# A change to a kernel

A Trainium2 kernel in raw Bass. Each change is traced through the code before it is run; then its result is given, and at the end why.

## The inputs

From the reference program:

~~~python
kernel_name = 'mk_conv_attn_hybrid_d4_conv_nchw512_r4_017889'
~~~

The reference program's inputs, by name, type and shape:

~~~text
x: float32 [8, 128, 16, 16]
L0_conv_Wq: float32 [16, 128]
L0_conv_bq: float32 [16]
L0_conv_Wk: float32 [16, 128]
L0_conv_bk: float32 [16]
L0_conv_Wv: float32 [128, 128]
L0_conv_bv: float32 [128]
L0_conv_gamma: float32 [1]
L0_conv_Wf: float32 [128, 128]
L0_conv_bn_w: float32 [128]
L0_conv_bn_b: float32 [128]
L0_conv_bn_mean: float32 [128]
L0_conv_bn_var: float32 [128]
L1_conv_Wq: float32 [64, 128]
L1_conv_bq: float32 [64]
L1_conv_Wk: float32 [64, 128]
L1_conv_bk: float32 [64]
L1_conv_Wv: float32 [128, 128]
L1_conv_bv: float32 [128]
L1_conv_Ws: float32 [16, 128]
L1_conv_bs: float32 [16]
L1_conv_We: float32 [16, 128]
L1_conv_be: float32 [16]
L2_attn_Wq: float32 [128, 128]
L2_attn_bq: float32 [128]
L2_attn_Wk: float32 [128, 128]
L2_attn_bk: float32 [128]
L2_attn_Wv: float32 [128, 128]
L2_attn_bv: float32 [128]
L2_attn_Wo: float32 [128, 128]
L2_attn_bo: float32 [128]
L2_ffn_gate_w: float32 [128, 8]
L2_ffn_gate_b: float32 [8]
L2_ffn_w1: float32 [8, 128, 512]
L2_ffn_b1: float32 [8, 512]
L2_ffn_w2: float32 [8, 512, 128]
L2_ffn_b2: float32 [8, 128]
L3_attn_Wq: float32 [128, 128]
L3_attn_Wkv: float32 [128, 256]
L3_attn_Wo: float32 [128, 128]
L3_attn_bo: float32 [128]
L3_ffn_router_w: float32 [128, 8]
L3_ffn_w1: float32 [8, 128, 256]
L3_ffn_w2: float32 [8, 256, 128]
L3_ffn_w3: float32 [8, 128, 256]
~~~

## The kernel

This version passes the check below. Parts that the changes do not touch are left out, as marked.

~~~python
from contextlib import ExitStack
import numpy as np
import concourse.bass as bass
from concourse import mybir
F32 = mybir.dt.float32
F32R = mybir.dt.float32r
BF16 = mybir.dt.bfloat16
ALU = mybir.AluOpType
ACT = mybir.ActivationFunctionType
AX = mybir.AxisListType
P = 128
B = 8
N = 256
S = N // P
T = B * N
H, DH = 8, 16
KD = 16
QK1 = 64
E = 8
TOPK = 2
F2 = 512
F3 = 256
CH = 512
NCH = T // CH
BLK = B * P
BN_EPS = 1e-5
LN_EPS = 1e-5
PACK = [
    ("Wq0", KD), ("Wk0", KD), ("Wv0", P), ("Wf0", P), ("W1", 2 * QK1 + P + KD), ("We1", KD),
# ... lines 30 to 36 stand in the diff
]
AT = {}
# ... lines 39 to 43 left out
class Chain:
    def __init__(self, engine, sem):
        self.engine, self.sem, self.base, self.n, self.total = engine, sem, None, 0, 0
    def done(self, ins):
        ins.then_inc(self.sem, 1)
        self.n += 1
        return ins
    def wait(self):
        if self.base is None:
            self.engine.wait_ge(self.sem, self.total + self.n)
        else:
            self.engine.wait_ge(self.sem, self.base + self.n)
    def loop(self, i, per):
        self.total += self.n
        self.base, self.n, self.per = i * per + self.total, 0, per
    def end(self, times):
        assert self.n == self.per, (self.n, self.per)
        self.total += times * self.per
        self.base, self.n = None, 0
def build(nc, a, out):
    ctx = ExitStack()
    with ctx:
        def sb(name, shape, dt=F32):
            return ctx.enter_context(nc.sbuf_tensor(name, shape, dt))
        def sem(name):
            return ctx.enter_context(nc.semaphore(name))
        ps = ctx.enter_context(nc.psum_tensor("ps", [P, 8, CH], F32))
# ... lines 71 to 73 left out
        def wc(name, lo=0, hi=None, rows=P):
            x, y = AT[name]
            return w[0:rows, x + lo:(y if hi is None else x + hi)]
# ... lines 77 to 81 left out
        var = sb("var", [P, B])
        rstd = sb("rstd", [P, B])
        xc = sb("xc", [P, B, P])
        sq = sb("sq", [P, B, P])
        lnT = sb("lnT", [P, BLK])
        xH = sb("xH", [P, T], F32R)
        xL = sb("xL", [P, T], F32R)
        acc = sb("acc", [P, T])
        gd = nc.dram_tensor("gates_scratch", [2, E, T], F32, kind="Internal").ap()
# ... lines 91 to 94 left out
        def own(name, shape, dt=F32):
            return room.enter_context(nc.sbuf_tensor(name, shape, dt))
        s_w, s_x, s_id = sem("packed_loaded"), sem("x_loaded"), sem("identb_ready")
        s_set_pe, s_set_v, s_set_p = sem("setup_pe"), sem("setup_dve"), sem("setup_pool")
# ... lines 99 to 105 stand in the diff
        q0 = own("q0", [KD, CH])
        k0 = own("k0", [KD, CH])
# ... lines 108 to 124 left out
        m = {n: sem("l01_" + n) for n in names}
        block = room.enter_context(nc.Block())
        chv, chp = Chain(None, dve_s), Chain(None, pool_s)
# ... lines 128 to 134 stand in the diff
            chp.done(pool.memset(halfs[:], -0.5))
            pool.wait_ge(s_w, 16)
            chp.done(pool.tensor_scalar(bn_s[:], wc("bn_var"), BN_EPS, None, ALU.add))
            chp.wait()
# ... lines 139 to 149 stand in the diff
                        return wc(name, i * P, (i + 1) * P).rearrange("p (h d) -> p h d", h=H)[:, None].to_broadcast([P, B, H, DH])
                    def angle(name):
# ... lines 152 to 156 left out
                    chp.wait()
                    chp.done(pool.tensor_tensor(o, o, r, ALU.add))
                    chp.wait()
                chp.done(pool.tensor_copy(dst[:, :, 2 * P:], wc(plain, 2 * P, 3 * P)[:, None].to_broadcast([P, B, P])))
            chp.wait()
            pool.memset(acc[:], 0.0).then_inc(s_rot, 1)
        @block.tensor
        def _(pe):
            pe.wait_ge(s_w, 16)
            pe.matmul(ps[:, 0, 0:P], wc("Wv0"), wc("Wf0"), start=True, stop=True)
# ... lines 167 to 173 stand in the diff
                    vt = pe.matmul(ps[:, 2, i * P:(i + 1) * P], xs[:, i * P:(i + 1) * P], gM[:], start=True, stop=True)
                vt.then_inc(m["vtp"], 1)
# ... lines 176 to 196 left out
                f.then_inc(m["fp"], 1)
# ... lines 198 to 201 left out
                pe.matmul(ps[0:KD, 5, :], wc("We1"), x1[:], start=True, stop=True).then_inc(m["kep"], 1)
# ... lines 203 to 221 left out
        def _(act):
            act.wait_ge(s_set_v, 3)
            act.preload_act_table(ACT.Exp)
            with act.Fori(0, 4) as j:
                act.wait_ge(m["vtp"], j + 1)
                act.activation(vT0[:], ps[:, 2, :].rearrange("p (a b) -> p a b", a=4), ACT.Copy).then_inc(m["vt0"], 1)
                act.wait_ge(m["nm"], j + 1)
                for i in range(4):
                    act.activation(A0[:, i, :], ps[:, 3 + i // 2, (i % 2) * N:(i % 2 + 1) * N], ACT.Exp,
                                   bias=nm0[:, i:i + 1], accum_out=sm0[:, i:i + 1]).then_inc(m["ex"], 1)
                act.wait_ge(m["atp"], 2 * j + 1)
                act.activation(AT0[:, 0:2, :], ps[:, 5, :].rearrange("p (a b) -> p a b", a=2), ACT.Copy).then_inc(m["at0a"], 1)
                act.wait_ge(m["fp"], j + 1)
                act.activation(x1[:], ps[:, 0, :], ACT.Relu, bias=bn_t[:], scale=bn_s[:]).then_inc(m["x1"], 1)
                act.wait_ge(m["kep"], j + 1)
                act.activation(ke1[:], ps[0:KD, 5, :], ACT.Identity, bias=wc("be1", rows=KD)).then_inc(m["ke"], 1)
                act.wait_ge(m["z"], j + 1)
                act.activation(g1[:], g1[:], ACT.Exp, scale=-1.0 / QK1).then_inc(m["ez"], 1)
                act.wait_ge(m["nm1"], j + 1)
                for b in range(2):
                    act.activation(a1[:, b, :], ps[:, 6, b * KD:(b + 1) * KD], ACT.Exp, bias=nm1[:, b:b + 1],
                                   accum_out=sm1[:, b:b + 1]).then_inc(m["ex1"], 1)
        @block.vector
        def _(dve):
# ... lines 246 to 249 left out
            dve.tensor_scalar(gM[:], ps[:, 0, 0:P], wc("gamma"), None, ALU.mult).then_inc(s_set_v, 1)
            dve.tensor_scalar(bn_t[:], ps[:, 0, P:P + 1], wc("gamma"), wc("bn_mean"), ALU.mult, ALU.subtract).then_inc(s_set_v, 1)
# ... lines 252 to 254 left out
            with dve.Fori(0, 4) as j:
                chv.loop(j, 5)
                dve.wait_ge(m["qkp"], j + 1)
                dve.tensor_scalar(q0[:], ps[0:KD, 0, :], wc("bq0", rows=KD), None, ALU.add).then_inc(m["qk0"], 1)
                dve.tensor_scalar(k0[:], ps[0:KD, 1, :], wc("bk0", rows=KD), None, ALU.add).then_inc(m["qk0"], 1)
# ... lines 260 to 269 left out
                dve.tensor_tensor(pr1[:], ps[:, 1:5, 0:272], wc("bias1")[:, None].to_broadcast([P, 4, 272]), ALU.add).then_inc(m["pr"], 1)
# ... lines 271 to 273 left out
                dve.tensor_reduce(g1[:], qk1[:], AX.X, ALU.add).then_inc(m["z"], 1)
# ... lines 275 to 279 left out
                dve.tensor_tensor(vd1[:], pr1[:, :, 2 * QK1:2 * QK1 + P], g1[:, :, None].to_broadcast([P, 4, P]), ALU.mult).then_inc(m["vd"], 1)
# ... lines 281 to 286 left out
                dve.tensor_tensor(a1[:], a1[:], sm1[:, :, None].to_broadcast([P, 2, KD]), ALU.mult).then_inc(m["a1"], 1)
                dve.wait_ge(m["a1p"], j + 1)
                dve.tensor_copy(aT1[:], ps[0:KD, 7, 0:2 * P].rearrange("p (b c) -> p b c", b=2)).then_inc(m["aT1"], 1)
                dve.wait_ge(m["tp"], j + 1)
# ... lines 291 to 297 left out
        mx2 = own("mx2", [P, B, H])
        o2 = own("o2", [P, B, P])
# ... lines 300 to 323 stand in the diff
        @block2.gpsimd
# ... lines 325 to 341 stand in the diff
                act.wait_ge(m2["ep"], s + 1)
                act.activation(sc2[:], sc2[:], ACT.Exp).then_inc(m2["e"], 1)
                act.wait_ge(m2["otp"], s + 1)
# ... lines 345 to 351 stand in the diff
                e.then_inc(m2["ltp"], 1)
                pe.wait_ge(m2["lt"], s + 1)
                pe.wait_ge(s_rot, 1)
                for g in range(2):
                    pe.wait_ge(m2["qkv"], 2 * s + g)
                    for b in range(4):
                        i = 4 * g + b
                        e = pe.matmul(ps[:, 4 + b, 0:3 * P], lnT[:, i * P:(i + 1) * P], wb2[:, i, :], start=True, stop=True)
                    e.then_inc(m2["qp"], 1)
                pe.wait_ge(m2["on"], s + 1)
                for b in range(B):
                    e = pe.transpose(ps[:, b // 4, (b % 4) * P:(b % 4 + 1) * P], o2[:, b, :], ident)
                e.then_inc(m2["otp"], 1)
                pe.wait_ge(m2["ot"], s + 1)
                for b in range(B):
                    e = pe.matmul(ps[:, 2 + b // 4, (b % 4) * P:(b % 4 + 1) * P], oT2[:, b * P:(b + 1) * P], wc("Wo2"),
                                  start=True, stop=True)
                e.then_inc(m2["op"], 1)
                pe.wait_ge(m2["done"], s + 1)
# ... lines 371 to 378 stand in the diff
                    dve.tensor_tensor(qkv[:, 4 * g:4 * g + 4, :], ps[:, 4:8, 0:3 * P], bb2[:, 4 * g:4 * g + 4, :],
                                      ALU.add).then_inc(m2["qkv"], 1)
# ... lines 381 to 388 left out
                dve.tensor_tensor(sc2[:], sc2[:], mx2[:, :, None].to_broadcast([P, B, B, H]), ALU.subtract).then_inc(m2["ep"], 1)
# ... lines 390 to 399 left out
                    chv.wait()
                dve.tensor_tensor(o2[:].rearrange("p b (h d) -> p b h d", h=H), o2[:].rearrange("p b (h d) -> p b h d", h=H),
# ... lines 402 to 414 stand in the diff
            gmx = own(f"gmx_{layer}", [P, B])
# ... lines 416 to 432 stand in the diff
            blk = room.enter_context(nc.Block())
# ... lines 434 to 453 stand in the diff
                        sp.dma_start(out.rearrange("b c n -> c b n")[:, 2 * c:2 * c + 2, :],
                                     acc[:, c * CH:(c + 1) * CH].rearrange("c (b n) -> c b n", b=2)).then_inc(fin["st"], 16)
                    sp.wait_ge(fin["st"], 16 * NCH)
# ... lines 457 to 507 stand in the diff
                    x.then_inc(gs["ltp"], 1)
                    pe.wait_ge(gs["lt"], s + 1 + gi)
# ... lines 510 to 513 left out
                    for b in range(B):
                        x = pe.transpose(ps[0:E, 3 + b // 4, (b % 4) * P:(b % 4 + 1) * P], lg[:, b, :], ident)
# ... lines 516 to 555 stand in the diff
                        x.then_inc(fin["tp"], 1)
# ... lines 557 to 564 stand in the diff
                    chv.done(dve.tensor_copy(gate_feature_major(xH, s), lnv))
                    chv.wait()
                    dve.tensor_tensor(gate_feature_major(xL, s), lnv, gate_feature_major(xH, s).bitcast(F32), ALU.subtract).then_inc(gs["xl"], 1)
# ... lines 568 to 576 left out
                    dve.tensor_tensor(lg[:], lg[:], gmx[:, :, None].to_broadcast([P, B, E]), ALU.subtract).then_inc(gs["ep"], 1)
# ... lines 578 to 598 left out
                    else:
# ... lines 600 to 604 left out
                        chv.wait()
                        dve.tensor_tensor(lg[:], lg[:], gmx[:, :, None].to_broadcast([P, B, E]), ALU.mult).then_inc(gs["g"], 1)
# ... lines 607 to 652 stand in the diff
        experts(0, a["ex2"], 1, F2, "gate2", "gateb2")
        room.close()
# ... lines 655 to 659 left out
        xsH, xsL = own("xsH", [P, N], F32R), own("xsL", [P, N], F32R)
        q3H, q3L = own("q3H", [P, 2, N], F32R), own("q3L", [P, 2, N], F32R)
        k3H, k3S = own("k3H", [P, 2, N], F32R), own("k3S", [P, 2, N], F32R)
        v3r = own("v3r", [P, S, P])
        vp3 = own("vp3", [P, S, H, 3, DH], BF16)
# ... lines 665 to 672 left out
        m3 = {n: sem("at3_" + n) for n in
              ("wl ltp lt xl xs qp kp vp qh ql kh ks vb vr v2 v sp sb sub ex p tp pt op o otp ot fp done tbo").split()}
        block4 = room.enter_context(nc.Block())
# ... lines 676 to 708 stand in the diff
            with act.Fori(0, B) as b:
                act.wait_ge(m3["qp"], b + 1)
                act.activation(q3H[:], ps[:, 0, :].rearrange("p (g n) -> p g n", g=2), ACT.Copy, scale=DH ** -0.5).then_inc(m3["qh"], 1)
                act.wait_ge(m3["kp"], b + 1)
# ... lines 713 to 718 stand in the diff
                                   ACT.Copy).then_inc(m3["sb"], 1)
                rounded(0)
                for g in range(4):
                    if g + 1 < 4:
                        rounded(g + 1)
                    act.wait_ge(m3["sub"], (b * 4 + g + 1) * 4)
                    if g >= 2:
                        act.wait_ge(m3["tp"], b * H + 2 * g - 2)
                    for i in range(4):
                        act.activation(p3[:, g % 2, i, :], s3[:, g % 2, i, :], ACT.Exp,
# ... lines 729 to 735 stand in the diff
                x.then_inc(m3["ltp"], 1)
# ... lines 737 to 743 stand in the diff
                        o = ps[:, bank, g * N:(g + 1) * N]
                        pe.matmul(o, wh[:, g * P:(g + 1) * P], xsH[:], start=True, stop=False)
# ... lines 746 to 753 left out
                x.then_inc(m3["vp"], 1)
                def scores(g):
# ... lines 756 to 762 left out
                    x.then_inc(m3["sp"], 1)
                pe.wait_ge(m3["ql"], b + 1)
                pe.wait_ge(m3["ks"], b + 1)
# ... lines 766 to 772 stand in the diff
                        pe.wait_ge(m3["p"], (b * 4 + g + 1) * 4)
                    if h >= 2:
                        pe.wait_ge(m3["pt"], b * H + h - 1)
# ... lines 776 to 779 left out
                    x.then_inc(m3["tp"], 1)
                    if h % 2 == 0 and g + 2 < 4:
                        scores(g + 2)
                    pe.wait_ge(m3["pt"], b * H + h + 1)
# ... lines 784 to 796 left out
                x.then_inc(m3["fp"], 1)
        @block4.vector
        def _(dve):
            chv.engine = dve
            for name, wh, wl in (("Wq3", wq3H, wq3L), ("Wk3", wk3H, wk3L), ("Wv3", wv3H, wv3L)):
                chv.done(dve.tensor_copy(wh[:], wc(name)))
                chv.wait()
                dve.tensor_tensor(wl[:], wc(name), wh[:].bitcast(F32), ALU.subtract).then_inc(m3["wl"], 1)
            chv.done(dve.tensor_copy(wo3[:, 0], wc("Wo3")))
            chv.wait()
            chv.done(dve.tensor_tensor(wtmp[:], wc("Wo3"), wo3[:, 0], ALU.subtract))
            chv.wait()
# ... lines 809 to 823 stand in the diff
                dve.scalar_tensor_tensor(q3L[:], ps[:, 0, :].rearrange("p (g n) -> p g n", g=2), DH ** -0.5,
                                         q3H[:].bitcast(F32), ALU.mult, ALU.subtract).then_inc(m3["ql"], 1)
                dve.wait_ge(m3["kh"], b + 1)
                dve.scalar_tensor_tensor(k3S[:], k3H[:].bitcast(F32), wc("kmask"), ps[:, 1, :].rearrange("p (g n) -> p g n", g=2),
                                         ALU.mult, ALU.add).then_inc(m3["ks"], 1)
                dve.wait_ge(m3["vb"], b + 1)
                dve.tensor_tensor(v3r[:].rearrange("p s (h d) -> p s h d", h=H), vbank().rearrange("p s (h d) -> p s h d", h=H),
                                  vp3[:, :, :, 0, :], ALU.subtract).then_inc(m3["vr"], 1)
                def centre(g):
# ... lines 833 to 835 left out
                    for i in range(4):
                        dve.tensor_scalar(s3[:, g % 2, i, :], s3[:, g % 2, i, :], mx3[:, g, i:i + 1], None,
                                          ALU.subtract).then_inc(m3["sub"], 1)
                def normalise(g):
                    dve.wait_ge(m3["ex"], (b * 4 + g + 1) * 4)
# ... lines 841 to 844 left out
                    for i in range(4):
                        dve.tensor_scalar(p3[:, g % 2, i, :], p3[:, g % 2, i, :], sm3[:, g, i:i + 1], None,
                                          ALU.mult).then_inc(m3["p"], 1)
                def evacuate(h):
                    dve.wait_ge(m3["tp"], b * H + h + 1)
                    if h >= 2:
                        dve.wait_ge(m3["op"], b * H + h - 1)
                    dve.tensor_copy(pT3[:, h % 2], psb(h % 2)[:, 0:2 * N].rearrange("p (k n) -> p k n", k=2)).then_inc(m3["pt"], 1)
# ... lines 853 to 862 left out
                with nc.allow_low_precision(reason="the reference's output here is bfloat16; the sum itself is float32"):
                    dve.tensor_reduce(o3b[:].rearrange("p s (h d) -> p s h d", h=H),
                                           ps[:, 6:8, 0:384].rearrange("p s (h a d) -> p s h d a", h=H, a=3), AX.X, ALU.add).then_inc(m3["o"], 1)
                dve.wait_ge(m3["otp"], b + 1)
                dve.tensor_copy(oT3[:], psb(0)[:, 0:N]).then_inc(m3["ot"], 1)
                dve.wait_ge(m3["fp"], b + 1)
                dve.wait_ge(m3["tbo"], S)
                tb = t[:, :, bass.ds(b, 1), :].rearrange("p s b c -> p s (b c)")
                dve.tensor_tensor(tb, tb, vbank(), ALU.add).then_inc(m3["done"], 1)
# ... lines 872 to 874 left out
def _layout(inp):
    def rows(v):
        return np.tile(np.asarray(v).reshape(1, -1), (P, 1))
# ... lines 878 to 884 left out
        return np.repeat(x.reshape(P, H, 1, DH), 2, axis=2).reshape(P, 2 * H * DH)
# ... lines 886 to 890 left out
    parts = {
# ... lines 892 to 895 left out
        "Wq3": slots(inp["L3_attn_Wq"]), "Wk3": slots(inp["L3_attn_Wkv"][:, :P]), "Wv3": inp["L3_attn_Wkv"][:, P:],
        "Wo3": inp["L3_attn_Wo"], "router3": inp["L3_ffn_router_w"], "ident": np.eye(P),
# ... lines 898 to 904 stand in the diff
        "bo2": rows(inp["L2_attn_bo"]), "gateb2": rows(inp["L2_ffn_gate_b"]), "bo3": rows(inp["L3_attn_bo"]),
        "cosq": rows(cos * DH ** -0.5), "sinq": rows(sin * DH ** -0.5), "cosk": rows(cos), "sink": rows(sin),
        "earlier": rows(np.tril(np.ones((E, E)), -1)),
    }
# ... lines 909 to 915 stand in the diff
    from concourse import bacc
# ... lines 917 to 924 left out
~~~

## The check

Each version is built for the chip and then run in the instruction-level simulator with its race detector on. The run must end, and the outputs must be finite and agree with the reference within bounds. A version can fail by a data race, a semaphore race, a deadlock, NaN or inf, wrong values, a read of memory that it has not written, or a refusal by the build. The simulator fills memory that was never written with NaN and refuses most reads of bytes that still belong to an earlier tile. The race detector takes semaphore waits and drains, with what follows from them, as order. Queue order serves between TensorE's matmuls and transposes, except in the row-tile case below; on another engine it does not order a compute instruction's write after an earlier compute instruction's read, whatever the distance. It also counts as data races, when nothing orders them, two engines on one PSUM bank and 32-partition quadrant, reads included; two matmuls from different row tiles of one tiling mode into one bank and quadrant; and two Pool instructions in which different Q7 cores both read or both write the same 16 partitions, the cores being counted from each operand's start partition. A wait on an engine's compute instruction covers its earlier compute instructions. Most reads of SBUF or PSUM bytes last written under another tensor's name are refused, padding included.

## Change 1, to the kernel above

~~~diff
--- before.py
+++ after.py
@@ -30,7 +30,7 @@
     ("Wqkv2", 3 * P), ("Wqk2r", 2 * P), ("Wo2", P), ("gate2", E),
     ("Wq3", 2 * P), ("Wk3", 2 * P), ("Wv3", P), ("Wo3", P), ("router3", E),
     ("ident", P), ("bv0", 1), ("bn_w", 1), ("bn_b", 1), ("bn_mean", 1), ("bn_var", 1),
-    ("bq0", 1), ("bk0", 1), ("be1", 1), ("b1", E * F2 // P), ("b2", E), ("gamma", 1), ("kmask", 1),
+    ("bq0", 1), ("bk0", 1), ("be1", 1), ("gamma", 1), ("kmask", 1),
     ("bias1", 2 * QK1 + P + KD), ("bqkv2", 3 * P), ("bqk2r", 2 * P), ("bo2", P), ("gateb2", E),
     ("bo3", P), ("cosq", B * DH), ("sinq", B * DH), ("cosk", B * DH), ("sink", B * DH),
     ("earlier", E * E),
@@ -99,7 +99,6 @@
         s_rot = sem("rotated_ready")
         s_out = sem("out_stored")
         dve_s, pool_s = sem("dve_steps"), sem("pool_steps")
-        xall = own("xall", [P, T])
         xs = own("xs", [P, CH])
         gM = own("gM", [P, P])
         bn_inv, bn_s, bn_t = (own(n, [P, 1]) for n in ("bn_inv", "bn_s", "bn_t"))
@@ -128,7 +127,10 @@
         @block.sync
         def _(sp):
             sp.dma_start(w[:], a["pack"]).then_inc(s_w, 16)
-            sp.dma_start(xall[:].rearrange("c (b n) -> c b n", b=B), a["x"].rearrange("b c n -> c b n")).then_inc(s_x, 16)
+            with sp.Fori(0, 4) as j:
+                sp.wait_ge(m["fp"], j)
+                sp.dma_start(xs[:].rearrange("c (b n) -> c b n", b=2),
+                             a["x"][bass.ds(2 * j, 2)].rearrange("b c n -> c b n")).then_inc(m["xs"], 16)
         @block.gpsimd
         def _(pool):
             chp.engine = pool
@@ -139,11 +141,6 @@
             chp.done(pool.tensor_tensor(bn_inv[:], bn_s[:], halfs[:, 0:1], ALU.pow))
             chp.wait()
             pool.tensor_tensor(bn_s[:], wc("bn_w"), bn_inv[:], ALU.mult).then_inc(s_set_p, 1)
-            pool.wait_ge(s_x, 16)
-            with pool.Fori(0, 4) as j:
-                pool.wait_ge(m["tp"], j)
-                pool.wait_ge(s_w, 16)
-                pool.tensor_copy(xs[:], xall[:, bass.ds(j * CH, CH)]).then_inc(m["xs"], 1)
             for dst, plain, turned in ((wb2, "Wqkv2", "Wqk2r"), (bb2, "bqkv2", "bqk2r")):
                 for i, (c_, s_) in enumerate((("cosq", "sinq"), ("cosk", "sink"))):
                     def heads(name):
@@ -167,7 +164,7 @@
             pe.matmul(ps[:, 0, P:P + 1], wc("Wf0"), wc("bv0"), start=True, stop=True).then_inc(s_set_pe, 1)
             pe.wait_ge(s_set_v, 2)
             with pe.Fori(0, 4) as j:
-                pe.wait_ge(m["xs"], j + 1)
+                pe.wait_ge(m["xs"], 16 * j + 16)
                 pe.matmul(ps[0:KD, 0, :], wc("Wq0"), xs[:], start=True, stop=True)
                 pe.matmul(ps[0:KD, 1, :], wc("Wk0"), xs[:], start=True, stop=True).then_inc(m["qkp"], 1)
                 for i in range(4):
@@ -300,24 +297,23 @@
         oT2 = own("oT2", [P, BLK])
         ln = {n: sem("ln_" + n) for n in "cen sqr var rst nrm".split()}
         def ln_vector(dve, ch, s, n):
-            ts = t[:, bass.ds(s, 1), :, :].rearrange("p s b c -> p (s b) c")
+            ts = t[:, s]
             ch.done(dve.tensor_reduce(mu[:], ts, AX.X, ALU.add))
             ch.wait()
             ch.done(dve.tensor_scalar(mu[:], mu[:], 1.0 / P, None, ALU.mult))
             ch.wait()
             dve.tensor_tensor(xc[:], ts, mu[:, :, None].to_broadcast([P, B, P]), ALU.subtract).then_inc(ln["cen"], 1)
             dve.wait_ge(ln["sqr"], n + 1)
-            dve.tensor_reduce(var[:], sq[:], AX.X, ALU.add).then_inc(ln["var"], 1)
+            ch.done(dve.tensor_reduce(var[:], sq[:], AX.X, ALU.add))
+            ch.wait()
+            dve.tensor_scalar(var[:], var[:], 1.0 / P, LN_EPS, ALU.mult, ALU.add).then_inc(ln["var"], 1)
             dve.wait_ge(ln["rst"], n + 1)
             dve.tensor_tensor(xc[:], xc[:], rstd[:, :, None].to_broadcast([P, B, P]), ALU.mult).then_inc(ln["nrm"], 1)
         def ln_scalar(act, n):
             act.wait_ge(ln["cen"], n + 1)
             act.activation(sq[:], xc[:], ACT.Square).then_inc(ln["sqr"], 1)
-        def ln_pool(pool, ch, n):
+        def ln_pool(pool, n):
             pool.wait_ge(ln["var"], n + 1)
-            pool.wait_ge(s_w, 16)
-            ch.done(pool.tensor_scalar(var[:], var[:], 1.0 / P, LN_EPS, ALU.mult, ALU.add))
-            ch.wait()
             pool.tensor_tensor(rstd[:], var[:], halfs[:], ALU.pow).then_inc(ln["rst"], 1)
         m2 = {n: sem("at2_" + n) for n in "ltp lt qp qkv ep e on otp ot op done tbo".split()}
         block2 = room.enter_context(nc.Block())
@@ -325,17 +321,15 @@
         def _(pool):
             chp.engine = pool
             pool.wait_ge(s_rot, 1)
-            with pool.Fori(0, S) as s:
-                chp.loop(s, 1)
-                ln_pool(pool, chp, s)
+            for s in range(S):
+                ln_pool(pool, s)
                 pool.wait_ge(ln["nrm"], s + 1)
-                ts = t[:, bass.ds(s, 1), :, :].rearrange("p s b c -> p (s b) c")
+                ts = t[:, s]
                 pool.tensor_tensor(ts, ts, wc("bo2")[:, None].to_broadcast([P, B, P]), ALU.add).then_inc(m2["tbo"], 1)
-            chp.end(S)
         @block2.scalar
         def _(act):
             act.preload_act_table(ACT.Exp)
-            with act.Fori(0, S) as s:
+            for s in range(S):
                 ln_scalar(act, s)
                 act.wait_ge(m2["ltp"], s + 1)
                 act.activation(lnT[:], ps[:, 0:2, :].rearrange("p a b -> p (a b)"), ACT.Copy).then_inc(m2["lt"], 1)
@@ -345,7 +339,7 @@
                 act.activation(oT2[:], ps[:, 0:2, :].rearrange("p a b -> p (a b)"), ACT.Copy).then_inc(m2["ot"], 1)
         @block2.tensor
         def _(pe):
-            with pe.Fori(0, S) as s:
+            for s in range(S):
                 pe.wait_ge(ln["nrm"], s + 1)
                 for b in range(B):
                     e = pe.transpose(ps[:, b // 4, (b % 4) * P:(b % 4 + 1) * P], xc[:, b, :], ident)
@@ -371,8 +365,7 @@
         @block2.vector
         def _(dve):
             chv.engine = dve
-            with dve.Fori(0, S) as s:
-                chv.loop(s, 37)
+            for s in range(S):
                 ln_vector(dve, chv, s, s)
                 for g in range(2):
                     dve.wait_ge(m2["qp"], 2 * s + g + 1)
@@ -402,13 +395,15 @@
                                   mx2[:][:, :, :, None].to_broadcast([P, B, H, DH]), ALU.mult).then_inc(m2["on"], 1)
                 dve.wait_ge(m2["op"], s + 1)
                 dve.wait_ge(m2["tbo"], s + 1)
-                ts = t[:, bass.ds(s, 1), :, :].rearrange("p s b c -> p (s b) c")
+                ts = t[:, s]
                 dve.tensor_tensor(ts, ts, ps[:, 2:4, :].rearrange("p a (b c) -> p (a b) c", c=P), ALU.add).then_inc(m2["done"], 1)
-            chv.end(S)
         gs = {n: sem("gate_" + n) for n in "ltp lt xh xl lgp ep e g gp gT st".split()}
         def gate_feature_major(xT, s):
-            return xT[:].rearrange("p (b s n) -> p b s n", b=B, s=S)[:, :, bass.ds(s, 1), :].rearrange("p b s n -> p b (s n)")
+            return xT[:].rearrange("p (b s n) -> p b s n", b=B, s=S)[:, :, s, :]
         def experts(layer, w_in, n_up, hid, gate_w, gate_b):
+            hc = hid // P
+            wcols = (n_up + 1) * hid
+            n_bias = hc + 1 if layer == 0 else 0
             room.close()
             lg = own(f"lg_{layer}", [P, B, E])
             pg = own(f"pg_{layer}", [P, B, E])
@@ -416,17 +411,21 @@
             cmp = own(f"cmp_{layer}", [P, B, E, E])
             cmq = own(f"cmq_{layer}", [P, B, E, E])
             gT = own(f"gT_{layer}", [E, BLK])
-            wraw = own(f"wraw_{layer}", [P, 2, 2 * F2])
-            wH = own(f"wH_{layer}", [P, 2, 2 * F2], F32R)
-            wL = own(f"wL_{layer}", [P, 2, 2 * F2], F32R)
+            wraw = own(f"wraw_{layer}", [P, 2, wcols + n_bias])
+            wH = own(f"wH_{layer}", [P, 2, wcols], F32R)
+            wL = own(f"wL_{layer}", [P, 2, wcols], F32R)
             G = own(f"G_{layer}", [P, 2, T])
-            hraw = own(f"hraw_{layer}", [P, 2, 4, CH])
-            hH = own(f"hH_{layer}", [P, 1, 4, CH], F32R)
-            hL = own(f"hL_{layer}", [P, 1, 4, CH], F32R)
+            hraw = own(f"hraw_{layer}", [P, 2, hc, CH])
+            hH = own(f"hH_{layer}", [P, 2, hc, CH], F32R)
+            hL = own(f"hL_{layer}", [P, 2, hc, CH], F32R)
             yg = own(f"yg_{layer}", [P, 2, CH])
-            hc = hid // P
-            wcols = (n_up + 1) * hid
-            z = {n: sem(f"ex{layer}_" + n) for n in "split hp act hm hH hl yp yg acc".split()}
+            def rounds(engine):
+                with engine.Fori(0, E // 2 - 1) as j:
+                    for k in range(2 * NCH):
+                        yield j, k, False
+                for k in range(2 * NCH):
+                    yield E // 2 - 1, k, True
+            z = {n: sem(f"ex{layer}_" + n) for n in "split wH hp act hm hH hl yp yg acc".split()}
             zw = [[sem(f"ex{layer}_w{p}"), sem(f"ex{layer}_g{p}")] for p in range(2)]
             fin = {n: sem(f"fin{layer}_" + n) for n in "tp done st".split()}
             gi = layer * S
@@ -434,20 +433,18 @@
             lnn = {0: 2, 1: 6}[layer]
             @blk.sync
             def _(sp):
-                with sp.Fori(0, S) as s:
+                for s in range(S):
                     sp.wait_ge(gs["gT"], s + 1 + gi)
-                    sp.wait_ge(s_w, 16)
-                    sp.dma_start(gd[layer].rearrange("e (b s n) -> e b s n", b=B, s=S)[:, :, bass.ds(s, 1), :].rearrange("e b s n -> e b (s n)"),
+                    sp.dma_start(gd[layer].rearrange("e (b s n) -> e b s n", b=B, s=S)[:, :, s, :],
                                  gT[:].rearrange("e (b n) -> e b n", b=B)).then_inc(gs["st"], 16)
                     sp.wait_ge(gs["st"], 16 * (s + 1 + gi))
                 with sp.Fori(0, E // 2) as j:
                     for p in range(2):
-                        sp.wait_ge(z["split"], 2 * (2 * j + p))
-                        sp.wait_ge(s_w, 16)
-                        sp.dma_start(wraw[:, p, 0:wcols], w_in[bass.ds(2 * j + p, 1)].rearrange("e p n -> p (e n)")).then_inc(zw[p][0], 16)
-                        sp.wait_ge(z["yg"], 4 * (2 * j + p))
-                        sp.wait_ge(s_w, 16)
-                        sp.dma_start(G[:, p, :], gd[layer][bass.ds(2 * j + p, 1), :].to_broadcast([P, T])).then_inc(zw[p][1], 16)
+                        e = 2 * j + p
+                        sp.wait_ge(z["split"], e)
+                        sp.dma_start(wraw[:, p, :], w_in[bass.ds(e, 1)].rearrange("e p n -> p (e n)")).then_inc(zw[p][0], 16)
+                        sp.wait_ge(z["yg"], NCH * e)
+                        sp.dma_start(G[:, p, :], gd[layer][bass.ds(e, 1), :].to_broadcast([P, T])).then_inc(zw[p][1], 16)
                 if layer == 1:
                     for c in range(NCH):
                         sp.wait_ge(fin["done"], c + 1)
@@ -457,51 +454,48 @@
             @blk.gpsimd
             def _(pool):
                 chp.engine = pool
-                with pool.Fori(0, S) as s:
-                    chp.loop(s, 1)
-                    ln_pool(pool, chp, s + lnn)
-                chp.end(S)
+                for s in range(S):
+                    ln_pool(pool, s + lnn)
                 if layer == 1:
                     chp.done(pool.memset(acc[:], 0.0))
                     chp.wait()
-                with pool.Fori(0, E // 2) as j:
-                    for p in range(2):
-                        e = 2 * j + p
-                        pool.wait_ge(zw[p][0], 16 * (j + 1))
-                        pool.wait_ge(z["yp"], 4 * j * 2 + 4 * p if p else 8 * j)
-                        pool.wait_ge(s_w, 16)
-                        pool.tensor_copy(wH[:, p, 0:wcols], wraw[:, p, 0:wcols]).then_inc(z["split"], 1)
-                        pool.wait_ge(z["split"], 2 * e + 1)
-                        pool.tensor_tensor(wL[:, p, 0:wcols], wraw[:, p, 0:wcols], wH[:, p, 0:wcols].bitcast(F32), ALU.subtract).then_inc(z["split"], 1)
-                        for c in range(NCH):
-                            pool.wait_ge(z["yg"], 4 * e + c + 1)
-                            pool.tensor_tensor(acc[:, c * CH:(c + 1) * CH], acc[:, c * CH:(c + 1) * CH], yg[:, c % 2, :], ALU.add).then_inc(z["acc"], 1)
+                pool.sem_inc(z["split"], 1)
+                pool.sem_inc(z["acc"], 1)
+                def lower(j, p):
+                    pool.wait_ge(z["wH"], 2 * j + p + 1)
+                    pool.tensor_tensor(wL[:, p, 0:wcols], wraw[:, p, 0:wcols], wH[:, p, 0:wcols].bitcast(F32), ALU.subtract).then_inc(z["split"], 1)
+                lower(0, 0)
+                for j, k, last in rounds(pool):
+                    if k == 1:
+                        lower(j, 1)
+                    if k == NCH + 1 and not last:
+                        lower(j + 1, 0)
+                    c = k % NCH
+                    pool.wait_ge(z["yg"], 2 * NCH * j + k + 1 + NCH)
+                    pool.tensor_tensor(acc[:, c * CH:(c + 1) * CH], acc[:, c * CH:(c + 1) * CH], yg[:, k % 2, :], ALU.add).then_inc(z["acc"], 1)
             @blk.scalar
             def _(act):
                 act.preload_act_table(ACT.Exp)
-                with act.Fori(0, S) as s:
+                for s in range(S):
                     ln_scalar(act, s + lnn)
                     act.wait_ge(gs["ltp"], s + 1 + gi)
                     act.activation(lnT[:], ps[:, 0:2, :].rearrange("p a b -> p (a b)"), ACT.Copy).then_inc(gs["lt"], 1)
                     act.wait_ge(gs["ep"], s + 1 + gi)
                     act.activation(pg[:], lg[:], ACT.Exp).then_inc(gs["e"], 1)
                 act.preload_act_table(ACT.Gelu if layer == 0 else ACT.Silu)
-                with act.Fori(0, E // 2) as j:
-                    for p in range(2):
-                        e = 2 * j + p
-                        for c in range(NCH):
-                            act.wait_ge(z["hl"], (8 * j + 4 * p + c) * 2)
-                            for h in range(hc):
-                                act.wait_ge(z["hp"], (8 * j + 4 * p + c) * hc + h + 1)
-                                act.wait_ge(s_w, 16)
-                                if layer == 0:
-                                    act.activation(hraw[:, 0, h, :], ps[:, h, :], ACT.Gelu,
-                                                   bias=wc("b1")[:, bass.ds(e * hc + h, 1)]).then_inc(z["act"], 1)
-                                else:
-                                    act.activation(hraw[:, 0, h, :], ps[:, 2 * h, :], ACT.Silu).then_inc(z["act"], 1)
+                for j, k, last in rounds(act):
+                    item = 2 * NCH * j + k
+                    act.wait_ge(z["hl"], 2 * item)
+                    for h in range(hc):
+                        act.wait_ge(z["hp"], item * hc + h + 1)
+                        if layer == 0:
+                            act.activation(hraw[:, k % 2, h, :], ps[:, h, :], ACT.Gelu,
+                                           bias=wraw[:, k // NCH, wcols + h:wcols + h + 1]).then_inc(z["act"], 1)
+                        else:
+                            act.activation(hraw[:, k % 2, h, :], ps[:, 2 * h, :], ACT.Silu).then_inc(z["act"], 1)
             @blk.tensor
             def _(pe):
-                with pe.Fori(0, S) as s:
+                for s in range(S):
                     pe.wait_ge(ln["nrm"], s + 1 + lnn)
                     for b in range(B):
                         x = pe.transpose(ps[:, b // 4, (b % 4) * P:(b % 4 + 1) * P], xc[:, b, :], ident)
@@ -516,40 +510,47 @@
                     x.then_inc(gs["gp"], 1)
                     pe.wait_ge(gs["gT"], s + 1 + gi)
                 pe.wait_ge(gs["xl"], S * (layer + 1))
-                with pe.Fori(0, E // 2) as j:
-                    for p in range(2):
-                        e = 2 * j + p
-                        pe.wait_ge(z["split"], 2 * e + 2)
-                        for c in range(NCH):
-                            item = 8 * j + 4 * p + c
-                            for h in range(hc):
-                                pe.wait_ge(z["act"] if layer == 0 else z["hm"], item * hc + (0 if layer == 1 else 0))
-                                for u in range(n_up):
-                                    at = u * hid + h * P
-                                    o = ps[:, n_up * h + u, :]
-                                    xa, xb = xH[:, bass.ds(c * CH, CH)], xL[:, bass.ds(c * CH, CH)]
-                                    pe.matmul(o, wH[:, p, at:at + P], xa, start=True, stop=False)
-                                    pe.matmul(o, wH[:, p, at:at + P], xb, start=False, stop=False)
-                                    x = pe.matmul(o, wL[:, p, at:at + P], xa, start=False, stop=True)
-                                x.then_inc(z["hp"], 1)
-                            pe.wait_ge(z["yg"], item)
-                            pe.wait_ge(z["hl"], 2 * item + 2)
-                            for h in range(hc):
-                                at = n_up * hid + h * P
-                                o = ps[:, 4 + c % 2, :]
-                                pe.matmul(o, wH[:, p, at:at + P], hH[:, 0, h, :], start=h == 0, stop=False)
-                                pe.matmul(o, wH[:, p, at:at + P], hL[:, 0, h, :], start=False, stop=False)
-                                x = pe.matmul(o, wL[:, p, at:at + P], hH[:, 0, h, :], start=False, stop=h == hc - 1)
-                            x.then_inc(z["yp"], 1)
+                pe.sem_inc(z["yp"], NCH)
+                def up(j, k):
+                    item, p = 2 * NCH * j + k, k // NCH % 2
+                    xa, xb = xH[:, (k % NCH) * CH:(k % NCH + 1) * CH], xL[:, (k % NCH) * CH:(k % NCH + 1) * CH]
+                    if k % NCH == 0:
+                        pe.wait_ge(z["split"], (item // NCH if isinstance(item, int) else 2 * j + k // NCH) + 2)
+                    for h in range(hc):
+                        if not (isinstance(item, int) and item == 0):
+                            pe.wait_ge(z["act"] if layer == 0 else z["hm"], (item - 1) * hc + h + 1)
+                        for u in range(n_up):
+                            at = u * hid + h * P
+                            o = ps[:, n_up * h + u, :]
+                            pe.matmul(o, wH[:, p, at:at + P], xa, start=True, stop=False)
+                            pe.matmul(o, wH[:, p, at:at + P], xb, start=False, stop=False)
+                            x = pe.matmul(o, wL[:, p, at:at + P], xa, start=False, stop=True)
+                        x.then_inc(z["hp"], 1)
+                def down(j, k):
+                    item, p = 2 * NCH * j + k, k // NCH
+                    pe.wait_ge(z["yg"], item - 1 + NCH)
+                    pe.wait_ge(z["hl"], 2 * item + 4)
+                    for h in range(hc):
+                        at = n_up * hid + h * P
+                        o = ps[:, 4 + k % 2, :]
+                        pe.matmul(o, wH[:, p, at:at + P], hH[:, k % 2, h, :], start=h == 0, stop=False)
+                        pe.matmul(o, wH[:, p, at:at + P], hL[:, k % 2, h, :], start=False, stop=False)
+                        x = pe.matmul(o, wL[:, p, at:at + P], hH[:, k % 2, h, :], start=False, stop=h == hc - 1)
+                    x.then_inc(z["yp"], 1)
+                up(0, 0)
+                for j, k, last in rounds(pe):
+                    if not (last and k == 2 * NCH - 1):
+                        up(j, k + 1)
+                    down(j, k)
                 if layer == 0:
-                    pe.wait_ge(z["acc"], E * NCH)
+                    pe.wait_ge(z["acc"], E * NCH + 1)
                     for s in range(S):
                         for b in range(B):
                             x = pe.transpose(ps[:, 2 * s + b // 4, (b % 4) * P:(b % 4 + 1) * P],
                                              acc[:, (b * S + s) * P:(b * S + s + 1) * P], ident)
                         x.then_inc(fin["tp"], 1)
                 else:
-                    pe.wait_ge(z["yg"], E * NCH)
+                    pe.wait_ge(z["yg"], E * NCH + NCH)
                     for c in range(NCH):
                         for i in range(4):
                             x = pe.transpose(ps[:, c, i * P:(i + 1) * P], t[:, i % 2, 2 * c + i // 2, :], ident)
@@ -557,8 +558,7 @@
             @blk.vector
             def _(dve):
                 chv.engine = dve
-                with dve.Fori(0, S) as s:
-                    chv.loop(s, 13 if layer == 0 else 16)
+                for s in range(S):
                     ln_vector(dve, chv, s, s + lnn)
                     dve.wait_ge(gs["lt"], s + 1 + gi)
                     lnv = lnT[:].rearrange("p (b n) -> p b n", b=B)
@@ -607,46 +607,55 @@
                     dve.wait_ge(gs["gp"], s + 1 + gi)
                     dve.wait_ge(gs["st"], 16 * (s + gi))
                     dve.tensor_copy(gT[:].rearrange("p (a b) -> p a b", a=2), ps[0:E, 3:5, :]).then_inc(gs["gT"], 1)
-                chv.end(S)
-                with dve.Fori(0, E // 2) as j:
-                    for p in range(2):
-                        e = 2 * j + p
-                        for c in range(NCH):
-                            item = 8 * j + 4 * p + c
-                            half = hc // 2
-                            if layer == 1:
-                                for h in range(hc):
-                                    dve.wait_ge(z["act"], item * hc + h + 1)
-                                    dve.tensor_tensor(hraw[:, 1, h, :], hraw[:, 0, h, :], ps[:, 2 * h + 1, :], ALU.mult).then_inc(z["hm"], 1)
-                            for g in range(2):
-                                if layer == 0:
-                                    dve.wait_ge(z["act"], item * hc + (g + 1) * half)
-                                else:
-                                    dve.wait_ge(z["hm"], item * hc + (g + 1) * half)
-                                if g == 0:
-                                    dve.wait_ge(z["yp"], item)
-                                src = hraw[:, layer, g * half:(g + 1) * half, :]
-                                dve.tensor_copy(hH[:, 0, g * half:(g + 1) * half, :], src).then_inc(z["hH"], 1)
-                                dve.wait_ge(z["hH"], 2 * item + g + 1)
-                                dve.tensor_tensor(hL[:, 0, g * half:(g + 1) * half, :], src,
-                                                  hH[:, 0, g * half:(g + 1) * half, :].bitcast(F32), ALU.subtract).then_inc(z["hl"], 1)
-                            dve.wait_ge(z["yp"], item + 1)
-                            if c == 0:
-                                dve.wait_ge(zw[p][1], 16 * (j + 1))
-                            dve.wait_ge(z["acc"], item if False else 8 * j + max(4 * p + c - 1, 0))
-                            gsl = G[:, p, c * CH:(c + 1) * CH]
-                            if layer == 0:
-                                dve.scalar_tensor_tensor(yg[:, c % 2, :], ps[:, 4 + c % 2, :], wc("b2")[:, bass.ds(e, 1)],
-                                                         gsl, ALU.add, ALU.mult).then_inc(z["yg"], 1)
-                            else:
-                                dve.tensor_tensor(yg[:, c % 2, :], ps[:, 4 + c % 2, :], gsl, ALU.mult).then_inc(z["yg"], 1)
+                dve.sem_inc(z["hl"], 2)
+                dve.sem_inc(z["yg"], NCH)
+                half = hc // 2
+                def upper(j, p):
+                    dve.wait_ge(zw[p][0], 16 * (j + 1))
+                    dve.wait_ge(z["yp"], NCH * (2 * j + p))
+                    dve.tensor_copy(wH[:, p, 0:wcols], wraw[:, p, 0:wcols]).then_inc(z["wH"], 1)
+                def gated(j, k):
+                    item, p, c = 2 * NCH * j + k, k // NCH, k % NCH
+                    dve.wait_ge(z["yp"], item + 1 + NCH)
+                    if c == 0:
+                        dve.wait_ge(zw[p][1], 16 * (j + 1))
+                    dve.wait_ge(z["acc"], item)
+                    gsl = G[:, p, c * CH:(c + 1) * CH]
+                    if layer == 0:
+                        dve.scalar_tensor_tensor(yg[:, k % 2, :], ps[:, 4 + k % 2, :], wraw[:, p, wcols + hc:wcols + hc + 1],
+                                                 gsl, ALU.add, ALU.mult).then_inc(z["yg"], 1)
+                    else:
+                        dve.tensor_tensor(yg[:, k % 2, :], ps[:, 4 + k % 2, :], gsl, ALU.mult).then_inc(z["yg"], 1)
+                upper(0, 0)
+                for j, k, last in rounds(dve):
+                    item = 2 * NCH * j + k
+                    if layer == 1:
+                        for h in range(hc):
+                            dve.wait_ge(z["act"], item * hc + h + 1)
+                            dve.tensor_tensor(hraw[:, k % 2, h, :], hraw[:, k % 2, h, :], ps[:, 2 * h + 1, :], ALU.mult).then_inc(z["hm"], 1)
+                    for g in range(2):
+                        dve.wait_ge(z["act"] if layer == 0 else z["hm"], item * hc + (g + 1) * half)
+                        if g == 0:
+                            dve.wait_ge(z["yp"], item - 1 + NCH)
+                        src, hi = hraw[:, k % 2, g * half:(g + 1) * half, :], hH[:, k % 2, g * half:(g + 1) * half, :]
+                        dve.tensor_copy(hi, src).then_inc(z["hH"], 1)
+                        dve.wait_ge(z["hH"], 2 * item + g + 1)
+                        dve.tensor_tensor(hL[:, k % 2, g * half:(g + 1) * half, :], src, hi.bitcast(F32), ALU.subtract).then_inc(z["hl"], 1)
+                    if k > 0:
+                        gated(j, k - 1)
+                    if k == 1:
+                        upper(j, 1)
+                    if k == NCH + 1 and not last:
+                        upper(j + 1, 0)
+                    if k == 2 * NCH - 1:
+                        gated(j, k)
                 if layer == 0:
                     for s in range(S):
                         dve.wait_ge(fin["tp"], s + 1)
                         dve.tensor_tensor(t[:, s], t[:, s], ps[:, 2 * s:2 * s + 2, :].rearrange("p a (b c) -> p (a b) c", c=P), ALU.add).then_inc(fin["done"], 1)
                     dve.wait_ge(fin["done"], S)
                 else:
-                    dve.wait_ge(z["acc"], E * NCH)
+                    dve.wait_ge(z["acc"], E * NCH + 1)
                     for c in range(NCH):
                         dve.wait_ge(fin["tp"], c + 1)
                         dve.tensor_tensor(acc[:, c * CH:(c + 1) * CH], acc[:, c * CH:(c + 1) * CH], ps[:, c, :], ALU.add).then_inc(fin["done"], 1)
@@ -676,33 +685,27 @@
         @block4.gpsimd
         def _(pool):
             chp.engine = pool
-            with pool.Fori(0, S) as s:
-                chp.loop(s, 1)
-                ln_pool(pool, chp, s + 4)
+            for s in range(S):
+                ln_pool(pool, s + 4)
                 pool.wait_ge(ln["nrm"], s + 5)
-                ts = t[:, bass.ds(s, 1), :, :].rearrange("p s b c -> p (s b) c")
+                ts = t[:, s]
                 pool.tensor_tensor(ts, ts, wc("bo3")[:, None].to_broadcast([P, B, P]), ALU.add).then_inc(m3["tbo"], 1)
-            chp.end(S)
-            pool.wait_ge(m3["xl"], S)
             with pool.Fori(0, B) as b:
-                chp.loop(b, 1)
-                pool.wait_ge(m3["vp"], b)
-                pool.wait_ge(s_w, 16)
-                pool.tensor_copy(xsH[:], xH[:, bass.ds(b * N, N)]).then_inc(m3["xs"], 1)
-                pool.tensor_copy(xsL[:], xL[:, bass.ds(b * N, N)]).then_inc(m3["xs"], 1)
-                pool.wait_ge(m3["vr"], b + 1)
-                pool.wait_ge(s_w, 16)
-                pool.tensor_copy(vp3[:, :, :, 1, :], v3r[:].rearrange("p s (h d) -> p s h d", h=H)).then_inc(m3["v2"], 1)
                 pool.wait_ge(m3["v2"], b + 1)
                 pool.tensor_tensor(vp3[:, :, :, 2, :], v3r[:].rearrange("p s (h d) -> p s h d", h=H), vp3[:, :, :, 1, :], ALU.subtract).then_inc(m3["v"], 1)
-                chp.done(pool.memset(var[:, 0:1], 0.0))
-            chp.end(B)
+        @block4.sync
+        def _(sp):
+            sp.wait_ge(m3["xl"], S)
+            with sp.Fori(0, B) as b:
+                sp.wait_ge(m3["vp"], b)
+                sp.dma_start(xsH[:].bitcast(F32), xH[:, bass.ds(b * N, N)].bitcast(F32)).then_inc(m3["xs"], 16)
+                sp.dma_start(xsL[:].bitcast(F32), xL[:, bass.ds(b * N, N)].bitcast(F32)).then_inc(m3["xs"], 16)
         def vbank():
             return ps[:, 6:8, 384:384 + P]
         @block4.scalar
         def _(act):
             act.preload_act_table(ACT.Exp)
-            with act.Fori(0, S) as s:
+            for s in range(S):
                 ln_scalar(act, s + 4)
                 act.wait_ge(m3["ltp"], s + 1)
                 act.activation(lnT[:], ps[:, 0:2, :].rearrange("p a b -> p (a b)"), ACT.Copy).then_inc(m3["lt"], 1)
@@ -713,6 +716,8 @@
                 act.activation(k3H[:], ps[:, 1, :].rearrange("p (g n) -> p g n", g=2), ACT.Copy).then_inc(m3["kh"], 1)
                 act.wait_ge(m3["vp"], b + 1)
                 act.activation(vp3[:, :, :, 0, :], vbank().rearrange("p s (h d) -> p s h d", h=H), ACT.Copy).then_inc(m3["vb"], 1)
+                act.wait_ge(m3["vr"], b + 1)
+                act.activation(vp3[:, :, :, 1, :], v3r[:].rearrange("p s (h d) -> p s h d", h=H), ACT.Copy).then_inc(m3["v2"], 1)
                 def rounded(g):
                     act.wait_ge(m3["sp"], b * 4 + g + 1)
                     act.activation(s3[:, g % 2], ps[:, 2 + 2 * (g % 2):4 + 2 * (g % 2), :].rearrange("p a (s n) -> p (a s) n", s=2),
@@ -729,7 +734,7 @@
                                        accum_out=sm3[:, g, i:i + 1]).then_inc(m3["ex"], 1)
         @block4.tensor
         def _(pe):
-            with pe.Fori(0, S) as s:
+            for s in range(S):
                 pe.wait_ge(ln["nrm"], s + 5)
                 for b in range(B):
                     x = pe.transpose(ps[:, b // 4, (b % 4) * P:(b % 4 + 1) * P], xc[:, b, :], ident)
@@ -737,7 +742,7 @@
                 pe.wait_ge(m3["lt"], s + 1)
             pe.wait_ge(m3["wl"], 3)
             with pe.Fori(0, B) as b:
-                pe.wait_ge(m3["xs"], 2 * b + 2)
+                pe.wait_ge(m3["xs"], 32 * b + 32)
                 pe.wait_ge(m3["done"], b)
                 for bank, wh, wl, what in ((0, wq3H, wq3L, "qp"), (1, wk3H, wk3L, "kp")):
                     for g in range(2):
@@ -766,7 +771,6 @@
                 scores(0)
                 scores(1)
                 pe.wait_ge(m3["v"], b + 1)
-                pe.wait_ge(m3["vb"], b + 1)
                 for h in range(H):
                     g = h // 2
                     if h % 2 == 0:
@@ -809,15 +813,13 @@
             chv.done(dve.tensor_copy(wo3[:, 1], wtmp[:]))
             chv.wait()
             chv.done(dve.tensor_tensor(wo3[:, 2], wtmp[:], wo3[:, 1], ALU.subtract))
-            with dve.Fori(0, S) as s:
-                chv.loop(s, 3)
+            for s in range(S):
                 ln_vector(dve, chv, s, s + 4)
                 dve.wait_ge(m3["lt"], s + 1)
                 lnv = lnT[:].rearrange("p (b n) -> p b n", b=B)
                 chv.done(dve.tensor_copy(gate_feature_major(xH, s), lnv))
                 chv.wait()
                 dve.tensor_tensor(gate_feature_major(xL, s), lnv, gate_feature_major(xH, s).bitcast(F32), ALU.subtract).then_inc(m3["xl"], 1)
-            chv.end(S)
             with dve.Fori(0, B) as b:
                 chv.loop(b, 12)
                 dve.wait_ge(m3["qh"], b + 1)
@@ -898,7 +900,7 @@
         "bv0": col(inp["L0_conv_bv"]), "bn_w": col(inp["L0_conv_bn_w"]), "bn_b": col(inp["L0_conv_bn_b"]),
         "bn_mean": col(inp["L0_conv_bn_mean"]), "bn_var": col(inp["L0_conv_bn_var"]),
         "bq0": col(inp["L0_conv_bq"]), "bk0": col(inp["L0_conv_bk"]), "be1": col(inp["L1_conv_be"]),
-        "b1": inp["L2_ffn_b1"].reshape(E * F2 // P, P).T, "b2": inp["L2_ffn_b2"].T, "gamma": rows(inp["L0_conv_gamma"]),
+        "gamma": rows(inp["L0_conv_gamma"]),
         "kmask": np.where(np.arange(P) % (2 * DH) < DH, 0.0, -1.0)[:, None],
         "bias1": rows(np.concatenate([inp[f"L1_conv_b{n}"] for n in "qkvs"])),
         "bqkv2": rows(np.concatenate([bq, bk, bv])), "bqk2r": rows(np.concatenate([swap(bq), swap(bk)])),
@@ -909,7 +911,8 @@
     pack = np.concatenate([np.asarray(parts[n], np.float32) for n, _ in PACK], 1)
     def down(x, hid):
         return x.reshape(E, hid // P, P, P).transpose(0, 2, 1, 3).reshape(E, P, hid)
-    ex2 = np.concatenate([inp["L2_ffn_w1"], down(inp["L2_ffn_w2"], F2)], 2)
+    ex2 = np.concatenate([inp["L2_ffn_w1"], down(inp["L2_ffn_w2"], F2), inp["L2_ffn_b1"].reshape(E, F2 // P, P).transpose(0, 2, 1),
+                          inp["L2_ffn_b2"][:, :, None]], 2)
     ex3 = np.concatenate([inp["L3_ffn_w1"], inp["L3_ffn_w3"], down(inp["L3_ffn_w2"], F3)], 2)
     return {"pack": pack, "x": inp["x"].reshape(B, P, N), "ex2": ex2, "ex3": ex3}
 def kernel(**inputs):
~~~

### Trace

1. Hunks in order.
   - PACK and `_layout` drop `b1` and `b2`; `ex2` gains 4+1 bias columns per expert.
   - `xall` goes. `xs` is loaded per trip by the sync queue, `m["xs"]` counts by 16, release moves from `m["tp"]` to `m["fp"]`.
   - The layer norm puts the var scaling on DVE; Pool keeps only the pow. The S loops become Python loops, with `t[:, s]`.
   - `experts`: `wraw` gets `wcols + n_bias` columns, `hH`/`hL` two slots, `hraw` slots alternate by k; new semaphore `wH`; primed `split`, `acc`, `yp`, `hl`, `yg`; the sync, Pool, ACT, PE and DVE loops are rewritten.
   - Block4: `xsH`/`xsL` are loaded by DMA, `vp3` slot 1 is written by ACT, and PE's wait on `vb` goes.

2. `xs` load. `sp.wait_ge(m["fp"], j)` precedes the DMA, and PE waits `16 * j + 16`. Trip 0: wait 0, DMA, 16. Trip 1: fp>=1, DMA, 32. Trip 3: fp>=3, 64. PE reached fp=j only after waiting for 16*j, so one load is in flight and the count is unambiguous. Does PE read `xs` after `fp`? Lines 176 to 196, 198 to 201 and 203 to 221 are left out. The printed readers are the q, k and v matmuls, all before `fp`, so nothing printed contradicts the new release.

3. Layer norm. DVE reduces into `var`, does `ch.done`, `ch.wait`, then scales in place and increments `ln["var"]`. Pool waits `n + 1` and writes `rstd`; DVE waits `ln["rst"]` before its multiply. Could Pool overwrite `rstd` for n+1 while DVE still reads it for n? Pool waits for DVE's later `var` increment, and that covers the earlier multiply. Could DVE rewrite `var` while Pool reads it? DVE has already waited `rst`. Outside a loop `Chain.wait` uses `total + n`; with Python loops n simply accumulates, and `loop` folds it into total later. The chains close.

4. Gate store. `gd[layer]...[:, :, s, :]` is [E, B, P], as is the view of `gT`. Sync waits `16 * (s + 1 + gi)` after each store, so the later reads of `gd` on that queue follow completion.

5. Shapes. Layer 0: hc=4, wcols=1024, n_bias=5, and `wraw` rows are 1029 wide. `ex2` is 512+512+4+1=1029 columns. Layer 1: 768 and 768. b1 transposed to [E, P, 4] and b2 to [E, P, 1] give the right value per partition. SBUF growth is about 16 KiB for `hH` and `hL`; the total cannot be formed exactly because allocations are left out.

6. Primed counts in the pipeline. PE `up` of item 0 waits split>=2: the prime 1 plus `lower(0, 0)`. ACT waits `hl >= 2*item`; with prime 2, item 1 passes at once and item 2 needs item 0's two `hl` increments, matching two `hraw` slots. DVE waits yp `item - 1 + NCH`, which is item-1 real downs, so the `hH` slot of item-2 is free. DVE `gated` waits acc>=item; with prime 1, that is item-1 real adds, so `yg` slot item-2 is free. PE `down` waits `yg` at item-1 real, freeing bank 4 + k%2. The primes come from the same engine that makes the later increments, in front of them.

7. Progress. DVE order is split(0), split(1), gated(0), upper(0,1), split(2). PE: up(0), up(1), down(0), up(2), down(1), up(3), down(2), then up(4), which needs split>=3, i.e. `lower(0, 1)`, placed before Pool's k=1 add and fed by DVE's `upper` at k=1. At k=5 `upper(1, 0)` waits yp>=8, four real downs, already issued. No cycle appears.

8. Who still reads `wraw`? Formerly only Pool's split read it, so `split` was a full release. Now three more reads exist:
   - ACT: `bias=wraw[:, k // NCH, wcols + h:wcols + h + 1]`
   - DVE: `wraw[:, p, wcols + hc:wcols + hc + 1]` in `gated`
   - DVE's `upper`, covered because `lower` waits on `wH`.

   Question: does sync hold the next load of a slot until the bias reads finish? The lines are `sp.wait_ge(z["split"], e)`, then the DMA of `wraw[:, p, :]`, then `sp.wait_ge(z["yg"], NCH * e)`, then the DMA of `G`.

9. Sync by hand in layer 0.
   - e=0: split>=0, load slot 0; yg>=0, load G slot 0.
   - e=1: split>=1, met by Pool's prime; load slot 1. Then yg>=4, met by `dve.sem_inc(z["yg"], NCH)` alone; load G slot 1.
   - e=2: split>=2, met by prime 1 plus `lower(0, 0)`. The DMA into `wraw[:, 0, :]`, all 1029 columns, is issued.

   `lower(0, 0)` is also the very event that lets PE start item 0. At that time PE has not made the first `hp`, so ACT has read no bias of expert 0. ACT reads `wraw[:, 0, 1024:1028]` for items 0 to 3, and DVE reads column 1028 in `gated` of items 0 to 3.

10. Does any other chain order those reads before the load? The load waits only on `split` and earlier sync waits. The `yg>=4` of e=1 would have needed four real items without the prime; with it, it needs none. The first wait for real items is `yg >= 8` at e=2, after the `wraw` load has been issued. Nothing connects ACT's Gelu to the load. The mirror also holds: e=3 waits split>=3 into slot 1, met by `lower(0, 1)` at Pool k=1, while the bias of expert 1 is read at items 4 to 7. In e=2's case sync still stands at yg>=8 first, that is after items 0 to 3, yet not after items 4 to 7. So each reload races with the biases.

11. The consequence in values: items of expert 0 may take expert 2's b1 and b2, finite but wrong. The unordered write and read come first as a data race. Layer 1 has no biases and no such reads, so its `split` release holds.

12. Block4. Sync waits `xl` at S, and `vp` at b covers PE's reads of `xsH` and `xsL`; PE waits `32 * b + 32`, the full sum of both DMAs. ACT waits `vr`, writes slot 1, Pool waits `v2` and writes slot 2, and `v` implies `vb` through `vr`. These close.

13. Weighing. The release of `wraw` in layer 0 is unordered against ACT's and DVE's bias reads on every schedule, because the wait is met before the first item begins. Wrong values are a consequence of the same fault. The unseen `xs` readers are a lesser doubt, of the same kind. The forecast is a data race.

Verdict before the run: it fails with a data race (chance of passing: 5 in 100).

### Result

The version failed with a data race.

~~~text
RaceCondition: Single-core race (core 0)
READ(wraw_0) without proper synchronization with prior op WRITE(wraw_0) that updates ex0_w0 to 32, but this READ only waited on ex0_w0 >= 16. The prior op is SDMA packets on HWDGE queue of SP (qSPDynamicHW) engines 0,1,2,3,4,5,6,7,8,9,10,11,12,13,14,15 (#11 on engine 0).
Prior Instruction I-641 :  SP DMACopy out=[dt.float32@wraw_0_set:[[2058, 128], [1, 1029]], R64[SP_bcreg0_lo:SP_bcreg0_hi]] in=[dt.float32@in_ex2_set:R[SP_tmp_639][[1029, 128], [1, 1029]], R64[SP_bcreg0_lo:SP_bcreg0_hi]] queue=qSPDynamicHW mode=Copy oob_is_err=True cce_op=AluOpType.bypass single_packet=False ant_dge_precooked=True  update:S[ex0_w0]+=16
Current Instruction I-782 : ACT Activation wait:S[ex0_hp]>=R[Activation_tmp_779] out=[dt.float32@hraw_0_set:[[4096, 128], [1, 512]]] in=[dt.float32@ps_set:[[4096, 128], [1, 512]], dt.float32@wraw_0_set+1024:[[2058, 128], [1, 1]], 1, 0] func=ActivationFunctionType.Gelu  update:S[ex0_act]++1
~~~

## Trying a fix

Steps 8 to 10 found it: I-641 is sync's `wraw_0` reload, raising `ex0_w0` to 32 after `split` alone; I-782 is ACT's Gelu reading bias column 1024, ordered only behind 16. The reload must also wait for the previous expert's `gated` reads, which `yg >= NCH * e` counts.

~~~diff
--- before.py
+++ after.py
@@ -443,6 +443,6 @@
                         e = 2 * j + p
                         sp.wait_ge(z["split"], e)
+                        sp.wait_ge(z["yg"], NCH * e)
                         sp.dma_start(wraw[:, p, :], w_in[bass.ds(e, 1)].rearrange("e p n -> p (e n)")).then_inc(zw[p][0], 16)
-                        sp.wait_ge(z["yg"], NCH * e)
                         sp.dma_start(G[:, p, :], gd[layer][bass.ds(e, 1), :].to_broadcast([P, T])).then_inc(zw[p][1], 16)
                 if layer == 1:
~~~

At e=2, `yg >= 8` is the prime of 4 plus items 0 to 3; each such `gated` follows ACT's bias reads through `act`, `hl` and `yp`. The later wait could deadlock, but `gated(3)` precedes `upper(1, 0)` on DVE, and `gated(7)` precedes `upper(1, 1)`, so no cycle forms. The larger doubt is a second fault later in the experts or in block4; the printed chains there appear closed. Chance of passing: 86 in 100.

The patched version passed the check.

The run confirms that the earlier `yg` wait orders the biases before the reload; the patched version was not run on a chip. It cures the fault. "previous expert's" means the slot's previous one, e-2: `NCH * e` includes the prime of 4. A slot's reload gives up its overlap with those items, in layer 1 too, which has no biases there; making the earlier wait only under `layer == 0`, with the wait in front of the `G` load kept, would spare that layer (not run).

## Why change 1 failed

A wait on `split` covers Pool's subtract and what Pool itself waited for. It does not cover ACT's reads of the same buffer or DVE's later ones; the rule comes from the check and the code.

Before the change, Pool alone read `wraw`, so `split` was a full release. The biases stood in `w`, which the printed code loads once.

A chip would be harmed: engines meet only through semaphores, so expert 2's biases could replace expert 0's (not run).

The trace in hindsight. The forecast was right. Steps 8 to 10 decided it: the bias reads were listed, then sync was run to e=2, and the first wait for real items was placed after that load. "Each reload races" also holds: e=4 follows only eight real items, while expert 2 serves items 8 to 11. Step 2 rested on left-out lines and step 5 left the space total open. The patched version leaves the `xs` lines and every allocation as they were and passes, which settles both for the check. The message names ACT; the DVE half is not named.

To carry over. When per-round operands move into a buffer that is reloaded, list every engine that reads the new columns and check that the reload's wait, or one in front of it on the same queue, covers each one, subtracting primed increments first.
